# A change to a kernel

A Trainium2 kernel in Tile for eight cores. Each change is traced through the code before it is run; then its result is given, and at the end why.

## The inputs

From the reference program:

~~~python
kernel_name = 'mk_decoder_postln_d1_seqx_r8_197fe4'
~~~

The reference program's inputs, by name, type and shape, before any split over the cores:

~~~text
x: bfloat16 [16, 56, 256]
ctx_1024: bfloat16 [16, 1500, 128]
L0_attn_Wq: bfloat16 [16, 256, 16]
L0_attn_bq: bfloat16 [16, 16]
L0_attn_Wk: bfloat16 [16, 256, 16]
L0_attn_bk: bfloat16 [16, 16]
L0_attn_Wv: bfloat16 [16, 256, 16]
L0_attn_bv: bfloat16 [16, 16]
L0_attn_Wo: bfloat16 [256, 256]
L0_attn_bo: bfloat16 [256]
L0_xattn_Wq: bfloat16 [256, 2048]
L0_xattn_Wk: bfloat16 [128, 2048]
L0_xattn_Wv: bfloat16 [128, 2048]
L0_xattn_Wo: bfloat16 [2048, 256]
L0_xattn_gq: bfloat16 [128]
L0_xattn_gk: bfloat16 [128]
L0_ffn_proj1: bfloat16 [1024, 256]
L0_ffn_proj1_bias: bfloat16 [1024]
L0_ffn_proj2: bfloat16 [256, 1024]
L0_ffn_proj2_bias: bfloat16 [256]
L0_ffn_gate_w: bfloat16 [256, 8]
~~~

## The kernel

This version passes the check below. Parts that the changes do not touch are left out, as marked.

~~~python
import ml_dtypes
import numpy as np
import concourse.bass as bass
import concourse.tile as tile
from concourse import mybir
F32 = mybir.dt.float32
BF16 = mybir.dt.bfloat16
AF = mybir.ActivationFunctionType
OP = mybir.AluOpType
AX = mybir.AxisListType
H = 16
Q = 56
NB = 2
NEG = -3.0e38
ROWS = ("core_a", "core_b", "hbm")
GROUP = [list(range(8))]
def input_shard_spec():
    return {
        "x": (ROWS, None, None),
        "ctx_1024": (ROWS, None, None),
    }
def tables():
    p = np.arange(128)
    ident = np.eye(128)
    causal = np.where((np.arange(64)[None, :] <= (p % 64)[:, None]) & (np.arange(64)[None, :] < Q), 0.0, NEG)
    quad = ((p // 16) % 4)[:, None] == np.arange(4)[None, :]
    half = (p // 64)[:, None] == np.arange(2)[None, :]
    return np.concatenate([ident, causal, quad, half], axis=1).astype(ml_dtypes.bfloat16)
class Psum:
    def __init__(self, make, pool):
        self.pools = pool if isinstance(pool, tuple) else None
        self.pool = pool[0] if self.pools else pool
        self.make, self.tile, self.users, self.slot = make, None, 0, None
    def __call__(self):
        if self.tile is None:
            self.tile = self.make(self.pool)
        return self.tile
class Plan:
    HOP, SLACK, SELF, EPS = 0.19, 0.3, 0.09, 0.06
    margin = 0.2
    def __init__(self, slots, start):
        self.ops, self.slots, self.start = [], {k: [start] * n for k, n in slots.items()}, start
    def op(self, alts, fn=None, after=(), use=(), pri=0.0, at=0.0, tag=None):
        if isinstance(alts, tuple):
            alts = [(alts[0], alts[1], fn)]
        o = dict(
            choices=alts,
            after=[a for a in after if a is not None and a["end"] is None],
            use=list(use),
            base=pri,
            at=at,
            tag=tag,
            end=None,
            eng=None,
        )
        self.ops.append(o)
        return o
    def keep_warm(self, out):
        last, more = None, []
        for c in out:
            if c[3]["eng"] == "pe":
                if last is not None and any(a <= last < b for a, b in self.windows):
                    n = int((c[0] - last - self.margin) / 0.06)
                    if n > 0:
                        more.append((last + 0.001, -1, lambda n=n: self.filler(n), c[3]))
                last = c[3]["end"]
        return sorted(out + more, key=lambda c: c[:2])
    def run(self, variants=((None, 1.5),)):
        if len(variants) > 1:
            variants = [min(variants, key=lambda v: self.simulate(*v)[0])]
        self.end, out = self.simulate(*variants[0])
        for c in self.keep_warm(out):
            c[2]()
    def simulate(self, shift, ahead):
        free = {e: self.start for e in ("pe", "act", "dve", "pool")}
        slots = {k: list(v) for k, v in self.slots.items()}
# ... lines 77 to 88 left out
        def settle(o, eng, end):
            o["eng"], o["end"] = eng, end
            for u in o["use"]:
                u.users -= 1
                u.last = max(u.last, end)
                if u.users == 0 and u.slot is not None:
                    slots[u.pool].append(u.last + self.HOP)
            for k in o["kids"]:
                k["left"] -= 1
                if k["left"] == 0:
                    admit(k)
# ... lines 100 to 153 left out
        return max(free.values()), out
def mm(*cols):
    return sum(max(0.022, c / 2350.0) for c in cols)
def t_act(n, psum=True, ptr=0):
    return 0.000833 * n + (0.051 if psum else 0.093) + 0.093 * ptr
def t_dve(n, rate=1.04):
    return 0.00104 / 1.04 * rate * n + 0.07
def kernel(tc: tile.TileContext, ins: dict, outs: list) -> None:
    nc = tc.nc
    ins = {k: v[tuple(slice(None) for _ in v.shape)] for k, v in ins.items()}
    out = outs[0][:, :, :]
    pe, act, dve, pool, sp = nc.tensor, nc.scalar, nc.vector, nc.gpsimd, nc.sync
# ... lines 166 to 173 left out
    ):
        P = Plan({"kp": 5, "av": 2}, 8.8)
        def wt(name, shape, dt=BF16):
            return W.tile(shape, dt, name=name)
        def kp(name, shape, dt=F32, pool="kp"):
            return Psum(lambda p: {"kp": KP, "av": AV}[p].tile(shape, dt, name=name, tag=p), pool)
        def st(name, shape, dt, bufs):
            box = []
            def get():
                if not box:
                    box.append(S.tile(shape, dt, name=name, tag=name, bufs=bufs))
                return box[0]
            return get
        tab = wt("tab", [128, 198])
        ctxn = wt("ctxn", [128, NB, 12, 130])
        wk = wt("wk", [128, H * 128])
        wv = wt("wv", [128, H * 128])
# ... lines 191 to 193 left out
        p1T = wt("p1T", [128, 2, 1024])
        p2T = wt("p2T", [128, 8, 256])
        sq_w = wt("sq_w", [128, H, 2, 16])
        sk_w = wt("sk_w", [128, H, 2, 16])
# ... lines 198 to 200 left out
        names = ("L0_attn_bq", "L0_attn_bk", "L0_attn_bv", "L0_attn_bo", "L0_xattn_gq", "L0_xattn_gk",
                 "L0_ffn_proj1_bias", "L0_ffn_proj2_bias")
        sizes = (256, 256, 256, 256, 128, 128, 1024, 256)
        row = {n: wt("r_" + n, [1, s]) for n, s in zip(names, sizes)}
        idle = wt("idle", [128, 512])
        ones = wt("ones", [128, 128])
        cx = ins["ctx_1024"]
        ctxT = wt("ctxT", [128, NB, 1536])
        tailT = wt("tailT", [128, NB, 16])
        def ld_ctx(eng, b):
            eng.dma_start(ctxn[:, b, 0:11, 0:128], cx[b][0:1408, :].rearrange("(t p) c -> p t c", p=128))
            eng.dma_start(ctxn[0:92, b, 11, 0:128], cx[b][1408:1500, :])
        def ld_ctxT(eng, b, lo, hi):
            eng.dma_start(ctxT[:, b, lo : min(hi, 1488)], cx[b][lo : min(hi, 1488), :], transpose=True)
            if hi == 1500:
                eng.dma_start(tailT[:, b, :], cx[b][1484:1500, :], transpose=True)
# ... lines 217 to 219 left out
        def ld_row(eng, nm):
            n = ins[nm]
            n = n.rearrange("h d -> (h d)") if len(n.shape) == 2 else n
            eng.dma_start(row[nm][:], n.rearrange("(o e) -> o e", o=1))
        with tc.manual_schedule():
            dve.memset(x_in[:], 0.0)
            dve.memset(ones[:], 1.0)
            dve.memset(idle[:], 0.0)
            act.dma_start(x_in[0:Q, :], ins["x"][0])
# ... lines 229 to 235 left out
            act.dma_start(wk[:, 0:1024], ins["L0_xattn_Wk"][:, 0:1024])
            act.preload_act_table_set("natural_log_exp_and_others")
            sp.dma_start(sv_w[:], so_d["v"])
            sp.dma_start(wk[:, 1024:2048], ins["L0_xattn_Wk"][:, 1024:2048])
# ... lines 240 to 248 left out
            ld_ctxT(sp, 1, 0, 1500)
            ld_ctx(sp, 1)
            sp.dma_start(wv[:], ins["L0_xattn_Wv"])
            sp.dma_start(wo[:], ins["L0_xattn_Wo"].rearrange("(h p) e -> p h e", p=128))
            sp.dma_start(p1T[:], ins["L0_ffn_proj1"], transpose=True)
            sp.dma_start(p2T[:], ins["L0_ffn_proj2"], transpose=True)
        AT = dict(x=11.9, tab=11.4, sq=12.9, sk=13.8, wk0=15.3, c00=14.6, sv=16.2, wk1=17.0, c01=17.7, so=18.1,
                  wkT=18.8, wq0=20.4, wq1=22.0, c02=22.8, n0=25.0, c10=26.5, c11=26.5, c12=26.5, n1=28.6,
                  wv=30.1, wo=33.4, p1=36.0, p2=38.0, bias=15.0)
        ident = tab[:, 0:128]
        causal = tab[:, 128:192]
        quad = tab[:, 192:196]
        half = tab[:, 196:198]
        epsk = wt("epsk", [128, 1], F32)
        dve.memset(epsk[:], 128.0e-5)
        eps1 = wt("eps1", [128, 1], F32)
        dve.memset(eps1[:], 1.0e-5)
        pool.memset(ctxn[:, :, :, 128:130], 1.0)
        x2 = wt("x2", [128, 256])
        dve.memset(x2[:], 0.0)
        def rsqrt_op(dst, src, bias, n, scale=1.0, **kw):
            def go():
                tmp = S.tile([128, n], F32, name="ln_tmp", tag="ln_tmp")
                act.activation(tmp[:], src(), AF.Ln, bias=bias, scale=scale)
                act.activation(dst(), tmp[:], AF.Exp, scale=-0.5)
            return P.op(("act", 2 * t_act(n) + 0.1), go, **kw)
        def copy_op(dst, src, n, bf16, **kw):
            return P.op(
                [
                    ("dve", t_dve(n, 0.52 if bf16 else 1.04), lambda: dve.tensor_copy(dst(), src())),
                    ("act", t_act(n), lambda: act.copy(dst(), src())),
                ],
                **kw,
            )
        def layernorm_ops(r, dst, p0, n, after, use, pri):
            sl = slice(p0, p0 + n)
            stt = st("st", [128, 6], F32, 3)
            mv = st("mv", [128, 2], F32, 3)
            lt = st("lt", [128, 1], F32, 3)
            rstd = st("rstd", [128, 1], F32, 3)
            def stats():
                dve.bn_stats(stt()[sl], r())
                dve.bn_aggr(mv()[sl], stt()[sl])
            def root():
                act.activation(lt()[sl], mv()[sl, 1:2], AF.Ln, bias=eps1[sl])
                act.activation(rstd()[sl], lt()[sl], AF.Exp, scale=-0.5)
            mid = st("mid", [128, 256], F32, 3)
            a = P.op(("dve", 0.48), stats, after=after, use=use, pri=pri)
            a_r = P.op(("act", 0.42), root, after=[a], pri=pri)
            a = P.op(
                ("dve", 0.4),
                lambda: dve.tensor_scalar(mid()[sl], r(), mv()[sl, 0:1], None, op0=OP.subtract),
                after=[a],
                use=use,
                pri=pri,
            )
            return P.op(
                ("dve", 0.25),
                lambda: dve.tensor_scalar(dst, mid()[sl], rstd()[sl], None, op0=OP.mult),
                after=[a, a_r],
                pri=pri,
            )
        warm = kp("warm", [128, 512], pool="av")
        def warm_up():
            for _ in range(6):
                pe.matmul(warm()[:], lhsT=ones[:], rhs=idle[:], start=True, stop=True)
        P.op(("pe", 2.4), warm_up, use=[warm], pri=-20, at=9.2)
        X = -10.0
        tp = kp("tp", [128, 2, 128], BF16)
        def x_transpose():
            for c in range(2):
                pe.transpose(tp()[:, c, :], x_in[:].rearrange("t (p j) -> t j p", j=2)[:, c, :], ident)
        a_tp = P.op(("pe", mm(128, 128)), x_transpose, use=[tp], pri=X, at=max(AT["x"], AT["tab"]))
        xT = wt("xT", [128, 2, 128])
        a_xT = P.op(("dve", 0.2), lambda: dve.tensor_copy(xT[:], tp()[:]), after=[a_tp], use=[tp], pri=X)
        xT2 = wt("xT2", [128, 2, NB, 2, 64])
        a_xT2 = P.op(
            ("pool", 1.1),
            lambda: pool.tensor_copy(
                xT2[:].rearrange("p c b r k -> p (c b) r k"),
                xT[:].rearrange("p c (b k) -> p (c b) k", b=NB).unsqueeze(2).to_broadcast([128, 4, 2, 64]),
            ),
            after=[a_xT],
# ... lines 332 to 334 left out
        def masked(u):
            pe.matmul(
                s_ps[u]()[:],
                lhsT=ident,
                rhs=causal.unsqueeze(1).to_broadcast([128, 8, 64]),
                start=True,
                stop=False,
                skip_group_check=True,
            )
        a_mask = [
            P.op(("pe", mm(512)), lambda u=u: masked(u), use=[s_ps[u]], pri=X, at=AT["tab"]) for u in range(2)
        ]
        qkw = [wt(f"qkw{i}", [128, 2, H, 16]) for i in range(2)]
        a_w = []
        for i, (raw, key) in enumerate(((sq_w, "sq"), (sk_w, "sk"))):
            src, dst = raw[:].rearrange("p h j d -> p j h d"), qkw[i]
            a_w.append(
                P.op(
                    [
                        ("dve", 0.2, lambda s=src, d=dst: dve.tensor_copy(d[:], s)),
                        ("act", 0.52, lambda s=src, d=dst: act.copy(d[:], s)),
                    ],
                    pri=X,
# ... lines 358 to 361 left out
        def project(i):
            for m in range(2):
                for c in range(2):
                    pe.matmul(
# ... lines 366 to 368 left out
                        start=(c == 0),
                        stop=False,
                    )
                pe.matmul(
                    qk_ps[i]()[:, m, :],
                    lhsT=row[("L0_attn_bq", "L0_attn_bk")[i]][:, 128 * m : 128 * m + 128],
                    rhs=ones[0:1, :],
                    start=False,
                    stop=True,
                )
        a_qk = [
            P.op(("pe", mm(*[128] * 6)), lambda i=i: project(i), after=[a_xT, a_w[i]], use=[qk_ps[i]], pri=X)
            for i in range(2)
        ]
        qT = wt("qT", [128, 2, 128])
        a_qT = P.op(
            ("act", t_act(256)),
            lambda: act.activation(qT[:], qk_ps[0]()[:], AF.Copy, scale=0.25),
            after=[a_qk[0]],
            use=[qk_ps[0]],
            pri=X,
        )
        kbd = wt("kbd", [128, 2, NB, 4, 64])
        quad32 = wt("quad32", [128, 4], F32)
        a_q32 = P.op(("act", 0.1), lambda: act.copy(quad32[:], quad), pri=X, at=AT["tab"])
        def spread_k():
            for m in range(2):
                dve.tensor_mul(
                    kbd[:, m, :, 0:2],
                    qk_ps[1]()[:, m, :].rearrange("p (b k) -> p b k", b=NB).unsqueeze(2).to_broadcast([128, NB, 2, 64]),
                    quad[:, 0:2].unsqueeze(1).unsqueeze(3).to_broadcast([128, NB, 2, 64]),
                )
        def spread_k2():
            for j in range(2, 4):
                act.activation(
                    kbd[:, :, :, j, :].rearrange("p m b k -> p (m b) k"),
                    qk_ps[1]()[:].rearrange("p m (b k) -> p (m b) k", b=NB),
                    AF.Copy,
                    scale=quad32[:, j : j + 1],
                )
# ... lines 409 to 418 left out
        def scores(u):
            for m in range(2):
                for b in range(NB):
                    pe.matmul(
                        s_ps[u]()[64 * b : 64 * b + 64, 4 * m : 4 * m + 4, :],
                        lhsT=qT[64 * u : 64 * u + 64, m, 64 * b : 64 * b + 64],
                        rhs=kbd[64 * u : 64 * u + 64, m, b],
                        start=False,
                        stop=True,
                        skip_group_check=True,
                    )
        def prob_t(u, ps):
            for g in range(4):
                pe.transpose(ps()[:, g, :], prob[u][:, 2 * g : 2 * g + 2, :], ident)
        def weigh(u):
            for g in range(4):
                pair = 4 * (g // 2) + 2 * u + g % 2
                for b in range(NB):
                    pe.matmul(
                        y_ps()[64 * b : 64 * b + 64, pair, :],
                        lhsT=pT[u][:, g, 64 * b : 64 * b + 64],
                        rhs=vbd[:, b, pair, :],
                        start=True,
                        stop=True,
                    )
# ... lines 444 to 472 left out
        def project_v():
            for b in range(NB):
                for c in range(2):
                    pe.matmul(
                        v_ps()[:, b, :],
                        lhsT=xT2[:, c, b].rearrange("p r k -> p (r k)"),
                        rhs=sv_w[:, :, c, :],
                        start=(c == 0),
                        stop=False,
                    )
                pe.matmul(v_ps()[:, b, :], lhsT=ones[0:1, :], rhs=row["L0_attn_bv"][:], start=False, stop=True)
        def spread_v():
            dve.tensor_mul(
                vbd[:, :, :, 0:32].rearrange("p b g (r d) -> p (b g) r d", r=2),
                v_ps()[:].rearrange("p b (g r d) -> p (b g) r d", g=8, r=2),
                half.unsqueeze(1).unsqueeze(3).to_broadcast([128, 16, 2, 16]),
            )
# ... lines 490 to 504 left out
        def mean():
            dve.reciprocal(rs[:], y_ps()[:, :, 32:34])
            dve.tensor_mul(
                y[:],
                y_ps()[:, :, 0:32].rearrange("p g (r d) -> p g r d", r=2),
                rs[:].unsqueeze(3).to_broadcast([128, 8, 2, 16]),
            )
        a = P.op(("dve", 0.6), mean, after=a_y, use=[y_ps], pri=X)
        yt_ps = kp("yt_ps", [128, 2, 128], BF16)
        def y_transpose():
            for m in range(2):
                pe.transpose(yt_ps()[:, m, :], y[:, 4 * m : 4 * m + 4], ident)
# ... lines 517 to 519 left out
        o_ps = kp("o_ps", [128, 256])
        def project_o(part):
            if part == 0:
                pe.matmul(o_ps()[:], lhsT=ident, rhs=x_in[:], start=True, stop=False)
                pe.matmul(o_ps()[:], lhsT=ones[0:1, :], rhs=row["L0_attn_bo"][:], start=False, stop=False)
            else:
                for m in range(2):
                    pe.matmul(o_ps()[:], lhsT=yT[:, m, :], rhs=so_w[:, m, :], start=False, stop=(m == 1))
# ... lines 528 to 532 left out
        def x1_transpose():
            for c in range(2):
                pe.transpose(x1t_ps()[:, c, :], x1[:, 128 * c : 128 * c + 128], ident)
        a = P.op(("pe", mm(128, 128)), x1_transpose, after=[a_x1], use=[x1t_ps], pri=X)
        x1T = wt("x1T", [128, 2, 128])
        a_x1T = P.op(("dve", 0.2), lambda: dve.tensor_copy(x1T[:], x1t_ps()[:]), after=[a], use=[x1t_ps], pri=X)
# ... lines 539 to 545 left out
        def bound():
            dve.tensor_reduce(gmax[:], g2r[:], axis=AX.X, op=OP.max, apply_absolute_value=True)
            dve.tensor_scalar(flag[:], gmax[:], 5.0, None, op0=OP.is_gt)
        a = P.op(
            ("dve", 0.2),
            lambda: dve.tensor_mul(g2r[:], row["L0_xattn_gq"][:], row["L0_xattn_gk"][:]),
            at=16.0,
        )
# ... lines 554 to 560 left out
        a_g2 = P.op(("dve", 0.07), lambda: dve.tensor_copy(g2[:], g2_ps()[:]), after=[a], use=[g2_ps])
        qp = wt("qp", [128, NB, H, Q])
        gather8 = wt("gather8", [128, 8, 128])
        spread8 = wt("spread8", [128, 8, 128])
# ... lines 565 to 567 left out
        P.op(
            ("pool", 1.0),
            lambda: pool.tensor_copy(spread8[:], ident[:, 0:128:16].unsqueeze(2).to_broadcast([128, 8, 128])),
            at=AT["tab"] + 1.5,
            pri=-1.0,
        )
        def queries(b, g, pri):
            q_ps = kp("q_ps", [128, 8, Q])
            qs = st("qs", [128, 8, Q], BF16, 4)
            qr = st("qr", [128, 8, Q], BF16, 4)
            rq = st("rq", [128, Q], BF16, 4)
            m_ps = kp("m_ps", [128, 9, Q])
            rqb = st("rqb", [128, 8 * Q], BF16, 4)
            qp_ps = kp("qp_ps", [128, 8, Q])
            def proj():
                for i in range(8):
                    h = 8 * g + i
                    for c in range(2):
                        pe.matmul(
                            q_ps()[:, i, :],
                            lhsT=wq[:, c, 128 * h : 128 * h + 128],
                            rhs=x1T[:, c, 64 * b : 64 * b + Q],
                            start=(c == 0),
                            stop=(c == 1),
                        )
            def fold():
                for i in range(8):
                    pe.matmul(qp_ps()[:, i], lhsT=wkT[:, 8 * g + i, :], rhs=qr()[:, i, :], start=True, stop=True)
            a0 = P.op(("pe", mm(*[56] * 16)), proj, after=[a_x1T], use=[q_ps], pri=pri, at=AT["wq1"])
            a = P.op(("act", t_act(448)), lambda: act.activation(qs()[:], q_ps()[:], AF.Square), after=[a0], use=[q_ps], pri=pri)
            a1 = P.op(("dve", t_dve(448)), lambda: dve.tensor_scalar(qr()[:], q_ps()[:], g2[:], None, op0=OP.mult), after=[a0, a_g2], use=[q_ps], pri=pri)
            def lengths():
                for i in range(8):
                    pe.matmul(m_ps()[:, 8, :], lhsT=gather8[:, i, :], rhs=qs()[:, i, :], start=(i == 0), stop=(i == 7))
            def spread():
                for i in range(8):
                    pe.matmul(m_ps()[:, i, :], lhsT=spread8[:, i, :], rhs=rq()[:], start=True, stop=True)
            a = P.op(("pe", mm(*[56] * 8)), lengths, after=[a], use=[m_ps], pri=pri)
            a = rsqrt_op(lambda: rq()[:], lambda: m_ps()[:, 8, :], eps1[:], Q, scale=1.0 / 128, after=[a], use=[m_ps], pri=pri)
            a = P.op(("pe", mm(*[56] * 8)), spread, after=[a], use=[m_ps], pri=pri)
            a = copy_op(
                lambda: rqb()[:], lambda: m_ps()[:, 0:8].rearrange("p a b -> p (a b)"), 448, False, after=[a], use=[m_ps], pri=pri
            )
            a1 = P.op(("pe", mm(*[56] * 8)), fold, after=[a1], use=[qp_ps], pri=pri)
            return P.op(
                ("dve", t_dve(448)),
                lambda: dve.tensor_mul(
# ... lines 615 to 621 left out
            )
        a_qp = {(b, g): queries(b, g, X + 1 if b == 0 else 4.2) for b in range(NB) for g in range(2)}
        def blk_cols(blk):
            return 512 if blk % 3 < 2 else 476
        def tile_rows(tt):
            return 128 if tt < 11 else 92
        def ctx_ready(blk, pri):
            b, k = divmod(blk, 3)
            if k < 2:
                return None
            return P.op(
                ("pool", 0.1),
                lambda: pool.tensor_copy(ctxT[:, b, 1488:1500], tailT[:, b, 4:16]),
                pri=-40,
                at=AT[f"c{b}{k}"],
            )
        ss_all = SSP.tile([128, 512], F32, name="ss_all")
        dve.memset(ss_all[:], 1.0)
        ss_ps = ss_all[:, 0:384].rearrange("p (a t h) -> p a t h", a=6, t=4)
        rk = wt("rk", [128, 6, 4, H], F32)
        final = wt("final", [128, 256])
        def norms(blk, pri):
            a_ct = ctx_ready(blk, pri)
            b, k = divmod(blk, 3)
            n = blk_cols(blk)
            done = []
            for h in range(H):
                ps = kp("k_ps", [128, 512], pool=("av", "kp") if blk < 2 else "kp")
                sq = st("sq", [128, 512], BF16, 14)
                kc = st("kc", [128, 512], BF16, 5)
                pick = {}
                def proj(h=h, ps=ps):
                    pe.matmul(
                        ps()[:, 0:n],
                        lhsT=wk[:, 128 * h : 128 * h + 128],
                        rhs=ctxT[:, b, 512 * k : 512 * k + n],
                        start=True,
                        stop=True,
                    )
                def by_act(ps=ps, sq=sq):
                    act.activation(sq()[:, 0:n], ps()[:, 0:n], AF.Square)
                def by_dve(ps=ps, kc=kc):
                    dve.tensor_copy(kc()[:, 0:n], ps()[:, 0:n])
                def by_pool(sq=sq, kc=kc):
                    pool.tensor_mul(sq()[:, 0:n], kc()[:, 0:n], kc()[:, 0:n])
                def reduce(h=h, sq=sq):
                    for t in range(4):
                        m = tile_rows(4 * k + t)
                        pe.matmul(
                            ss_ps[0:m, blk, t, h : h + 1],
                            lhsT=sq()[:, 128 * t : 128 * t + m],
                            rhs=ones[:, 0:1],
                            start=True,
                            stop=True,
                        )
                a = P.op(("pe", mm(512)), proj, after=[a_ct], use=[ps], pri=pri + h / 16, at=max(AT["wk0" if h < 8 else "wk1"], AT[f"c{b}{k}"]))
                e = P.op([("act", t_act(503), by_act), ("dve", t_dve(503), by_dve, None)], after=[a], use=[ps], pri=pri + h / 16)
                a = P.op(lambda e=e, f=by_pool: [("pool", 1.09, f)] if e["eng"] == "dve" else [], after=[e], pri=pri + h / 16)
                done.append(P.op(("pe", 0.085), reduce, after=[a], pri=pri + h / 16 - 0.2))
            return rsqrt_op(
                lambda: rk[:, blk].rearrange("p a b -> p (a b)"),
                lambda: ss_ps[:, blk].rearrange("p a b -> p (a b)"),
                epsk[:],
                64,
                after=done,
                pri=pri - 0.3,
            )
        def weighted(b, av, tt, pr):
            m = tile_rows(tt)
            for i in range(7):
                w_ = pr()[0:m, 128 * i : 128 * i + 128]
                if i < 6:
                    parts = [(av[i // 3], 129 * (i % 3), 0, 129)]
                else:
                    parts = [(av[0], 387, 0, 125), (av[1], 387, 125, 129)]
                for a_, at, lo, hi in parts:
                    pe.matmul(
                        a_()[:, at : at + hi - lo],
                        lhsT=w_,
                        rhs=ctxn[0:m, b, tt, lo:hi],
                        start=(tt == 0 and i % 3 == 0 and i < 6),
                        stop=(tt == 11),
                        skip_group_check=True,
                    )
        def attend(blk, av, a_rk, last, pri):
            b = blk // 3
            for t in range(4):
                tt = 4 * (blk % 3) + t
                m = tile_rows(tt)
                sc = st("sc", [128, H, Q], F32, 3)
                pr = st("pr", [128, H * Q], BF16, 5)
                both = []
                for g in range(2):
                    ps = kp("st_ps", [128, 8, Q])
                    def score(g=g, tt=tt, m=m, ps=ps):
                        pe.matmul(
                            ps()[0:m],
                            lhsT=ctxT[:, b, 128 * tt : 128 * tt + m],
                            rhs=qp[:, b, 8 * g : 8 * g + 8, :],
                            start=True,
                            stop=True,
                        )
                    def scale(g=g, t=t, m=m, ps=ps, sc=sc):
                        dve.tensor_mul(
                            sc()[0:m, 8 * g : 8 * g + 8],
                            ps()[0:m],
                            rk[0:m, blk, t, 8 * g : 8 * g + 8].unsqueeze(2).to_broadcast([m, 8, Q]),
                        )
                    a = P.op(("pe", mm(448)), score, after=[a_rk, a_qp[b, g]], use=[ps], pri=pri, tag=12 * b + tt)
                    both.append(P.op(("dve", t_dve(448)), scale, after=[a], use=[ps], pri=pri, tag=12 * b + tt))
                a = P.op(
                    ("act", t_act(896, False)),
                    lambda sc=sc, pr=pr, m=m: act.activation(pr()[0:m], sc()[0:m].rearrange("p a b -> p (a b)"), AF.Exp),
                    after=both,
                    pri=pri, tag=12 * b + tt,
                )
                last = P.op(("pe", mm(*[129] * 7) + 0.01), lambda tt=tt, pr=pr: weighted(b, av, tt, pr), after=[a, last], use=av, pri=pri, tag=12 * b + tt)
            return last
        def attend_shifted(b, av):
            def scaled(tt):
                blk, t, m = 3 * b + tt // 4, tt % 4, tile_rows(tt)
                sc = S.tile([128, H, Q], F32, name="sc", tag="sc", bufs=3)
                for g in range(2):
                    ps = KP.tile([128, 8, Q], F32, name="sf_ps", tag="kp")
                    pe.matmul(
                        ps[0:m],
                        lhsT=ctxT[:, b, 128 * tt : 128 * tt + m],
                        rhs=qp[:, b, 8 * g : 8 * g + 8, :],
                        start=True,
                        stop=True,
                    )
                    dve.tensor_mul(
                        sc[0:m, 8 * g : 8 * g + 8],
                        ps[0:m],
                        rk[0:m, blk, t, 8 * g : 8 * g + 8].unsqueeze(2).to_broadcast([m, 8, Q]),
                    )
                return sc[0:m].rearrange("p a b -> p (a b)"), m
            top = wt(f"top{b}", [128, H * Q], F32)
            dve.memset(top[:], -3.0e38)
            for tt in range(12):
                sc, m = scaled(tt)
                dve.tensor_max(top[0:m], top[0:m], sc)
            topb = S.tile([128, H * Q], BF16, name="topb", tag="topb", bufs=1)
            dve.tensor_copy(topb[:], top[:])
            tt_ps = KP.tile([128, 7, 128], BF16, name="tt_ps", tag="kp")
            for i in range(7):
                pe.transpose(tt_ps[:, i, :], topb[:, 128 * i : 128 * i + 128], ident)
            m32 = S.tile([128, 7], F32, name="m32", tag="m32", bufs=1)
            dve.tensor_reduce(m32[:], tt_ps[:], axis=AX.X, op=OP.max)
            mrep = S.tile([128, 7, 128], BF16, name="mrep", tag="mrep", bufs=1)
            dve.tensor_copy(mrep[:], m32[:].unsqueeze(2).to_broadcast([128, 7, 128]))
            for i in range(7):
                mb_ps = KP.tile([128, 128], F32, name="mb_ps", tag="kp")
                pe.matmul(mb_ps[:], lhsT=mrep[:, i, :], rhs=ident, start=True, stop=True)
                dve.tensor_copy(top[:, 128 * i : 128 * i + 128], mb_ps[:])
            for tt in range(12):
                sc, m = scaled(tt)
                dve.tensor_sub(sc, sc, top[0:m])
                pr = S.tile([128, H * Q], BF16, name="pr", tag="pr", bufs=5)
                act.activation(pr[0:m], sc, AF.Exp)
                weighted(b, av, tt, lambda pr=pr: pr)
        PARTS = ((0, 6), (6, 11), (11, 16))
        def values(b, av, last, pri):
            p0 = 64 * b
            rows_ = slice(p0, p0 + Q)
            an = st("an", [128, 7, 128], BF16, 2)
            rd = st("rd", [128, 7], F32, 2)
            aT = st("aT", [128, H * Q], BF16, 2)
            oT = st("oT", [128, H, Q], BF16, 2)
            def v(k):
                return av[k]()[:, 0:387].rearrange("p (n c) -> p n c", c=129)
            def recip():
                for k in range(2):
                    dve.reciprocal(rd()[:, 3 * k : 3 * k + 3], v(k)[:, :, 128])
                dve.reciprocal(rd()[:, 6:7], av[1]()[:, 390:391])
            def norm(k):
                dve.tensor_mul(
                    an()[:, 3 * k : 3 * k + 3, :],
                    v(k)[:, :, 0:128],
                    rd()[:, 3 * k : 3 * k + 3].unsqueeze(2).to_broadcast([128, 3, 128]),
                )
            def norm6():
                dve.tensor_scalar(an()[:, 6, 0:125], av[0]()[:, 387:512], rd()[:, 6:7], None, op0=OP.mult)
            def norm1():
                for i in range(3, 6):
                    act.activation(an()[:, i, :], v(1)[:, i - 3, 0:128], AF.Copy, scale=rd()[:, i : i + 1])
                act.activation(an()[:, 6, 125:128], av[1]()[:, 387:390], AF.Copy, scale=rd()[:, 6:7])
            a_r = P.op(("dve", 0.25), recip, after=[last], use=av, pri=pri)
            n0 = P.op(("dve", t_dve(384)), lambda: norm(0), after=[a_r], use=av, pri=pri)
            n6 = P.op(("dve", t_dve(125) + 0.1), norm6, after=[a_r], use=av, pri=pri)
            n1 = P.op(("act", 0.9), norm1, after=[a_r], use=av, pri=pri)
            at_ps = [kp("at_ps", [128, 3, 128], BF16), kp("at_ps", [128, 4, 128], BF16)]
            def trans(k):
                for i in range(3 + k):
                    pe.transpose(at_ps[k]()[:, i, :], an()[:, 3 * k + i, :], ident)
            a0 = P.op(("pe", mm(*[128] * 3)), lambda: trans(0), after=[n0], use=[at_ps[0]], pri=pri)
            a1 = P.op(("pe", mm(*[128] * 4)), lambda: trans(1), after=[n1, n6], use=[at_ps[1]], pri=pri)
            a0 = copy_op(lambda: aT()[:, 0:384], lambda: at_ps[0]()[:].rearrange("p a b -> p (a b)"), 384, True, after=[a0], use=[at_ps[0]], pri=pri)
            a1 = copy_op(lambda: aT()[:, 384:896], lambda: at_ps[1]()[:].rearrange("p a b -> p (a b)"), 512, True, after=[a1], use=[at_ps[1]], pri=pri)
            a_o = []
            for lo, hi in PARTS:
                ps = kp("ot_ps", [128, hi - lo, Q])
                def head(lo=lo, hi=hi, ps=ps):
                    for h in range(lo, hi):
                        pe.matmul(
                            ps()[:, h - lo, :],
                            lhsT=wv[:, 128 * h : 128 * h + 128],
                            rhs=aT()[:, Q * h : Q * h + Q],
                            start=True,
                            stop=True,
                        )
                a = P.op(("pe", mm(*[64] * (hi - lo))), head, after=[a0] + ([a1] if hi > 6 else []), use=[ps], pri=pri, at=AT["wv"])
                a_o.append(copy_op(lambda lo=lo, hi=hi: oT()[:, lo:hi], lambda ps=ps: ps()[:], Q * (hi - lo), False, after=[a], use=[ps], pri=pri))
            xt = kp("xot_ps", [128, 2, Q])
            xo = kp("xo_ps", [128, 256])
            xoT = st("xoT", [128, 2, Q], BF16, 2)
            def resid():
                pe.matmul(xo()[rows_], lhsT=ident[:, p0 : p0 + Q], rhs=x1[:], start=True, stop=False, skip_group_check=True)
            def out_proj(lo, hi):
                for h in range(lo, hi):
                    for c in range(2):
                        pe.matmul(
                            xt()[:, c, :],
                            lhsT=wo[:, h, 128 * c : 128 * c + 128],
                            rhs=oT()[:, h, :],
                            start=(h == 0 and c == 0),
                            stop=(h == 15),
                            skip_group_check=True,
                        )
            def back():
                for c in range(2):
                    pe.matmul(
                        xo()[rows_, 128 * c : 128 * c + 128],
                        lhsT=xoT()[:, c, :],
                        rhs=ident,
                        start=False,
                        stop=True,
                        skip_group_check=True,
                    )
            a = None
            for (lo, hi), o_ in zip(PARTS, a_o):
                a = P.op(("pe", mm(*[64] * (2 * (hi - lo)))), lambda lo=lo, hi=hi: out_proj(lo, hi), after=[a, o_], use=[xt], pri=pri, at=AT["wo"])
            a = P.op(("dve", t_dve(112)), lambda: dve.tensor_copy(xoT()[:], xt()[:]), after=[a], use=[xt], pri=pri)
            a_r = P.op(("pe", mm(256)), resid, after=[a0], use=[xo], pri=pri)
            a = P.op(("pe", mm(128, 128)), back, after=[a, a_r], use=[xo], pri=pri)
            return layernorm_ops(lambda: xo()[rows_], x2[rows_], p0, Q, [a], [xo], pri), a
        def ffn(parts):
            after, ahead = [p_[0] for p_ in parts], [p_[1] for p_ in parts]
            X = -30
            xt_ps = kp("xt_ps", [128, 2, 128], BF16)
            x2T = S.tile([128, 2, 128], BF16, name="x2T", tag="x2T")
            hT = S.tile([128, 8, 128], BF16, name="hT", tag="hT")
            def trans():
                for c in range(2):
                    pe.transpose(xt_ps()[:, c, :], x2[:, 128 * c : 128 * c + 128], ident)
            a = a_x2t = P.op(("pe", mm(128, 128)), trans, after=after, use=[xt_ps], pri=X)
            a_t = P.op(("dve", 0.2), lambda: dve.tensor_copy(x2T[:], xt_ps()[:]), after=[a], use=[xt_ps], pri=X)
            a_h = []
            for g in range(2):
                ps = kp("h_ps", [128, 4, 128])
                def bias(g=g, ps=ps):
                    for i in range(4):
                        j = 4 * g + i
                        pe.matmul(
                            ps()[:, i, :],
                            lhsT=row["L0_ffn_proj1_bias"][:, 128 * j : 128 * j + 128],
                            rhs=ones[0:1, :],
                            start=(i == 0),
                            stop=False,
                            skip_group_check=True,
                        )
                def up(g=g, ps=ps):
                    for i in range(4):
                        j = 4 * g + i
                        for c in range(2):
                            pe.matmul(
                                ps()[:, i, :],
                                lhsT=p1T[:, c, 128 * j : 128 * j + 128],
                                rhs=x2T[:, c, :],
                                start=False,
                                stop=(c == 1),
                                skip_group_check=True,
                            )
                a = P.op(("pe", mm(*[128] * 4)), bias, after=ahead, use=[ps], pri=X)
                a = P.op(("pe", mm(*[128] * 8)), up, after=[a, a_t], use=[ps], pri=X)
                a_h.append(
                    P.op(
                        ("act", t_act(512)),
                        lambda g=g, ps=ps: act.activation(hT[:, 4 * g : 4 * g + 4, :], ps()[:], AF.Gelu),
                        after=[a],
                        use=[ps],
                        pri=X,
                    )
                )
            P.op(("act", 1.3), lambda: act.preload_act_table_set("natural_log_exp_and_others"), after=a_h, pri=X)
            f_ps = kp("f_ps", [128, 256])
            def bias2():
                pe.matmul(f_ps()[:], lhsT=ones[0:1, :], rhs=row["L0_ffn_proj2_bias"][:], start=True, stop=False)
            def resid():
                pe.matmul(f_ps()[:], lhsT=ident, rhs=x2[:], start=False, stop=False)
            def down(g):
                for j in range(4 * g, 4 * g + 4):
                    pe.matmul(f_ps()[:], lhsT=hT[:, j, :], rhs=p2T[:, j, :], start=False, stop=(j == 7))
            a = P.op(("pe", mm(256)), bias2, after=ahead, use=[f_ps], pri=X)
            a = P.op(("pe", mm(256)), resid, after=after + [a, a_x2t], use=[f_ps], pri=X)
            for g in range(2):
                a = P.op(("pe", mm(*[256] * 4)), lambda g=g: down(g), after=[a, a_h[g]], use=[f_ps], pri=X)
            layernorm_ops(lambda: f_ps()[:], final[:], 0, 128, [a], [f_ps], X)
        a_rk = [norms(blk, 1.0 + blk) for blk in range(6)]
        av = [kp(f"av{k}", [128, 512], pool="av") for k in range(2)]
        last = None
        for blk in range(3):
            last = attend(blk, av, a_rk[blk], last, 1.0)
        x2_0 = values(0, av, last, 3.0)
        av2 = [kp(f"av{k}", [128, 512], pool="av") for k in range(2)]
        last = None
        for blk in range(3, 6):
            last = attend(blk, av2, a_rk[blk], last, 1.0)
        def filler(n):
            for _ in range(n):
                pe.matmul(ss_all[:, 384:512], lhsT=ones[:], rhs=idle[:, 0:128], start=True, stop=True)
        unsafe = []
        def read_flag():
            unsafe.append(nc.values_load(flag[0:1, 0:1], skip_runtime_bounds_check_because="only compared with 0"))
        P.op(("pool", 0.1), read_flag, after=[a_flag], at=50.0, pri=-40)
        behind = []
        mark = wt("mark", [1, 1])
        P.op(("pool", 0.06), lambda: behind.append(pool.memset(mark[:], 0.0)), at=60.0, pri=-40)
        ffn([x2_0, values(1, av2, last, -20)])
        P.filler, P.windows = filler, [(9.0, 24.0), (80.0, 200.0)]
        engines = {getattr(mybir.EngineType, n) for n in ("PE", "Activation", "DVE", "Pool")}
        with tc.manual_schedule(engines=engines):
            rng = np.random.default_rng(7)
            variants = [
                (lambda j, a=a, r=r: (a + r * j) / 16, ahead)
                for a in (20, 30, 40, 50)
                for r in (1.4, 1.9, 2.4, 2.9)
                for ahead in (1.0, 1.6, 2.4)
            ]
            for _ in range(80):
                at_ = rng.uniform(15, 55) + rng.uniform(1.2, 3.2) * np.arange(24) + rng.uniform(-4, 4, 24)
                variants.append((lambda j, at_=at_: at_[j] / 16, rng.uniform(0.8, 2.6)))
            P.run(variants)
            end = P.end
            with tc.If(unsafe[0] != 0):
                again = []
                for b in range(NB):
                    attend_shifted(b, av2)
                    P = Plan({"kp": 5, "av": 0}, end)
                    again.append(values(b, av2, None, 0.0))
                    if b == 1:
                        ffn(again)
                    P.filler, P.windows = filler, []
                    P.run()
        every = wt("every", [128, 8, 256])
        tc.hold_ready_signals(GROUP, behind[0].ins)
        with tc.collective(replica_groups=GROUP, shared_outs=[every[:]], sems=1) as cc:
            (recv,) = cc.sems
            cc.remote_dma_broadcast_einops(every[:], final[:], remote_sem=recv, repeat="R p f -> S p R f")
            cc.wait_inc(recv, 16, acquire=[every[:]])
        o4 = out.rearrange("(r b) i e -> b i r e", b=NB)
        for b in range(NB):
            nc.sync.dma_start(o4[b], every[64 * b : 64 * b + Q])
~~~

## The check

Each version is built for the chip and then run in the instruction-level simulator with its race detector on. The run must end, and the outputs must be finite and agree with the reference within bounds. A version can fail by a data race, a semaphore race, a deadlock, NaN or inf, wrong values, a read of memory that it has not written, or a refusal by the build. The simulator fills memory that was never written with NaN and refuses most reads of bytes that still belong to an earlier tile. Tile gives a tile its slot at its first write; tiles of one tag take their slots in the order in which the code first writes them, while other ready work may be reordered; a deadlock over slots is found when the kernel is built.

## Change 1, to the kernel above

~~~diff
--- before.py
+++ after.py
@@ -264,8 +264,9 @@
         eps1 = wt("eps1", [128, 1], F32)
         dve.memset(eps1[:], 1.0e-5)
         pool.memset(ctxn[:, :, :, 128:130], 1.0)
-        x2 = wt("x2", [128, 256])
-        dve.memset(x2[:], 0.0)
+        mhalf = wt("mhalf", [128, 1], F32)
+        dve.memset(mhalf[:], -0.5)
+        x2 = [wt(f"x2{b}", [128, 256]) for b in range(NB)]
         def rsqrt_op(dst, src, bias, n, scale=1.0, **kw):
             def go():
                 tmp = S.tile([128, n], F32, name="ln_tmp", tag="ln_tmp")
@@ -280,7 +281,7 @@
                 ],
                 **kw,
             )
-        def layernorm_ops(r, dst, p0, n, after, use, pri):
+        def layernorm_ops(r, dst, p0, n, after, use, pri, by_pool=False):
             sl = slice(p0, p0 + n)
             stt = st("st", [128, 6], F32, 3)
             mv = st("mv", [128, 2], F32, 3)
@@ -292,9 +293,12 @@
             def root():
                 act.activation(lt()[sl], mv()[sl, 1:2], AF.Ln, bias=eps1[sl])
                 act.activation(rstd()[sl], lt()[sl], AF.Exp, scale=-0.5)
+            def power():
+                pool.tensor_scalar(lt()[sl], mv()[sl, 1:2], 1.0e-5, None, op0=OP.add)
+                pool.tensor_tensor(rstd()[sl], lt()[sl], mhalf[sl], op=OP.pow)
             mid = st("mid", [128, 256], F32, 3)
             a = P.op(("dve", 0.48), stats, after=after, use=use, pri=pri)
-            a_r = P.op(("act", 0.42), root, after=[a], pri=pri)
+            a_r = P.op(("pool", 0.6) if by_pool else ("act", 0.42), power if by_pool else root, after=[a], pri=pri)
             a = P.op(
                 ("dve", 0.4),
                 lambda: dve.tensor_scalar(mid()[sl], r(), mv()[sl, 0:1], None, op0=OP.subtract),
@@ -703,6 +707,7 @@
                         stop=(tt == 11),
                         skip_group_check=True,
                     )
+        exps = []
         def attend(blk, av, a_rk, last, pri):
             b = blk // 3
             for t in range(4):
@@ -735,6 +740,7 @@
                     after=both,
                     pri=pri, tag=12 * b + tt,
                 )
+                exps.append(a)
                 last = P.op(("pe", mm(*[129] * 7) + 0.01), lambda tt=tt, pr=pr: weighted(b, av, tt, pr), after=[a, last], use=av, pri=pri, tag=12 * b + tt)
             return last
         def attend_shifted(b, av):
@@ -864,28 +870,29 @@
             a = P.op(("dve", t_dve(112)), lambda: dve.tensor_copy(xoT()[:], xt()[:]), after=[a], use=[xt], pri=pri)
             a_r = P.op(("pe", mm(256)), resid, after=[a0], use=[xo], pri=pri)
             a = P.op(("pe", mm(128, 128)), back, after=[a, a_r], use=[xo], pri=pri)
-            return layernorm_ops(lambda: xo()[rows_], x2[rows_], p0, Q, [a], [xo], pri), a
-        def ffn(parts):
-            after, ahead = [p_[0] for p_ in parts], [p_[1] for p_ in parts]
-            X = -30
-            xt_ps = kp("xt_ps", [128, 2, 128], BF16)
-            x2T = S.tile([128, 2, 128], BF16, name="x2T", tag="x2T")
-            hT = S.tile([128, 8, 128], BF16, name="hT", tag="hT")
+            return layernorm_ops(lambda: xo()[rows_], x2[b][rows_], p0, Q, [a], [xo], pri, b == 1), a
+        def ffn(b, part, a_pre, X):
+            p0 = 64 * b
+            rows_ = slice(p0, p0 + Q)
+            a_x2, ahead = part
+            xt_ps = kp("xt_ps", [128, 2, Q], BF16)
+            x2T = st("x2T", [128, 2, Q], BF16, 2)
+            hT = st("hT", [128, 8, Q], BF16, 2)
             def trans():
                 for c in range(2):
-                    pe.transpose(xt_ps()[:, c, :], x2[:, 128 * c : 128 * c + 128], ident)
-            a = a_x2t = P.op(("pe", mm(128, 128)), trans, after=after, use=[xt_ps], pri=X)
-            a_t = P.op(("dve", 0.2), lambda: dve.tensor_copy(x2T[:], xt_ps()[:]), after=[a], use=[xt_ps], pri=X)
+                    pe.transpose(xt_ps()[:, c, :], x2[b][rows_, 128 * c : 128 * c + 128], ident[rows_, p0 : p0 + Q])
+            a = a_x2t = P.op(("pe", mm(128, 128)), trans, after=[a_x2], use=[xt_ps], pri=X)
+            a_t = P.op(("dve", 0.15), lambda: dve.tensor_copy(x2T()[:], xt_ps()[:]), after=[a], use=[xt_ps], pri=X)
             a_h = []
             for g in range(2):
-                ps = kp("h_ps", [128, 4, 128])
+                ps = kp("h_ps", [128, 4, Q])
                 def bias(g=g, ps=ps):
                     for i in range(4):
                         j = 4 * g + i
                         pe.matmul(
                             ps()[:, i, :],
                             lhsT=row["L0_ffn_proj1_bias"][:, 128 * j : 128 * j + 128],
-                            rhs=ones[0:1, :],
+                            rhs=ones[0:1, 0:Q],
                             start=(i == 0),
                             stop=False,
                             skip_group_check=True,
@@ -897,36 +904,41 @@
                             pe.matmul(
                                 ps()[:, i, :],
                                 lhsT=p1T[:, c, 128 * j : 128 * j + 128],
-                                rhs=x2T[:, c, :],
+                                rhs=x2T()[:, c, :],
                                 start=False,
                                 stop=(c == 1),
                                 skip_group_check=True,
                             )
-                a = P.op(("pe", mm(*[128] * 4)), bias, after=ahead, use=[ps], pri=X)
-                a = P.op(("pe", mm(*[128] * 8)), up, after=[a, a_t], use=[ps], pri=X)
+                a = P.op(("pe", mm(*[56] * 4)), bias, after=[ahead], use=[ps], pri=X)
+                a = P.op(("pe", mm(*[64] * 8)), up, after=[a, a_t], use=[ps], pri=X)
                 a_h.append(
                     P.op(
-                        ("act", t_act(512)),
-                        lambda g=g, ps=ps: act.activation(hT[:, 4 * g : 4 * g + 4, :], ps()[:], AF.Gelu),
-                        after=[a],
+                        ("act", t_act(4 * Q)),
+                        lambda g=g, ps=ps: act.activation(hT()[:, 4 * g : 4 * g + 4, :], ps()[:], AF.Gelu),
+                        after=[a, *a_pre],
                         use=[ps],
                         pri=X,
                     )
                 )
-            P.op(("act", 1.3), lambda: act.preload_act_table_set("natural_log_exp_and_others"), after=a_h, pri=X)
             f_ps = kp("f_ps", [128, 256])
             def bias2():
-                pe.matmul(f_ps()[:], lhsT=ones[0:1, :], rhs=row["L0_ffn_proj2_bias"][:], start=True, stop=False)
+                pe.matmul(
+                    f_ps()[rows_], lhsT=ones[0:1, 0:Q], rhs=row["L0_ffn_proj2_bias"][:], start=True, stop=False, skip_group_check=True
+                )
             def resid():
-                pe.matmul(f_ps()[:], lhsT=ident, rhs=x2[:], start=False, stop=False)
+                pe.matmul(
+                    f_ps()[rows_], lhsT=ident[rows_, p0 : p0 + Q], rhs=x2[b][rows_], start=False, stop=False, skip_group_check=True
+                )
             def down(g):
                 for j in range(4 * g, 4 * g + 4):
-                    pe.matmul(f_ps()[:], lhsT=hT[:, j, :], rhs=p2T[:, j, :], start=False, stop=(j == 7))
-            a = P.op(("pe", mm(256)), bias2, after=ahead, use=[f_ps], pri=X)
-            a = P.op(("pe", mm(256)), resid, after=after + [a, a_x2t], use=[f_ps], pri=X)
+                    pe.matmul(
+                        f_ps()[rows_], lhsT=hT()[:, j, :], rhs=p2T[:, j, :], start=False, stop=(j == 7), skip_group_check=True
+                    )
+            a = P.op(("pe", mm(256)), bias2, after=[ahead], use=[f_ps], pri=X)
+            a = P.op(("pe", mm(256)), resid, after=[a_x2, a, a_x2t], use=[f_ps], pri=X)
             for g in range(2):
                 a = P.op(("pe", mm(*[256] * 4)), lambda g=g: down(g), after=[a, a_h[g]], use=[f_ps], pri=X)
-            layernorm_ops(lambda: f_ps()[:], final[:], 0, 128, [a], [f_ps], X)
+            layernorm_ops(lambda: f_ps()[rows_], final[rows_], p0, Q, [a], [f_ps], X, True)
         a_rk = [norms(blk, 1.0 + blk) for blk in range(6)]
         av = [kp(f"av{k}", [128, 512], pool="av") for k in range(2)]
         last = None
@@ -947,7 +959,10 @@
         behind = []
         mark = wt("mark", [1, 1])
         P.op(("pool", 0.06), lambda: behind.append(pool.memset(mark[:], 0.0)), at=60.0, pri=-40)
-        ffn([x2_0, values(1, av2, last, -20)])
+        a_pre = [P.op(("act", 1.3), lambda: act.preload_act_table_set("gelu_and_others"), after=exps, pri=-5)]
+        x2_1 = values(1, av2, last, -20)
+        ffn(0, x2_0, a_pre, -15)
+        ffn(1, x2_1, a_pre, -30)
         P.filler, P.windows = filler, [(9.0, 24.0), (80.0, 200.0)]
         engines = {getattr(mybir.EngineType, n) for n in ("PE", "Activation", "DVE", "Pool")}
         with tc.manual_schedule(engines=engines):
@@ -964,13 +979,10 @@
             P.run(variants)
             end = P.end
             with tc.If(unsafe[0] != 0):
-                again = []
                 for b in range(NB):
                     attend_shifted(b, av2)
                     P = Plan({"kp": 5, "av": 0}, end)
-                    again.append(values(b, av2, None, 0.0))
-                    if b == 1:
-                        ffn(again)
+                    ffn(b, values(b, av2, None, 0.0), [], -30)
                     P.filler, P.windows = filler, []
                     P.run()
         every = wt("every", [128, 8, 256])
~~~

### Trace

1. Hunks in order.
 - Setup: adds `mhalf` [128,1] F32, memset to -0.5. One `x2` becomes two tiles `x20` and `x21`, and `dve.memset(x2[:], 0.0)` goes.
 - `layernorm_ops`: gains `by_pool`, with `power()` on GpSimd touching `lt`, `mv`, `rstd`, `mhalf`.
 - `attend`: collects the 24 exp ops in `exps`.
 - `values`: writes `x2[b][rows_]`; batch 1 uses Pool for the root.
 - `ffn`: runs per batch with 56 columns. It touches `xt_ps`, `h_ps`, `f_ps` (tag kp), `x2T`, `hT` (bufs 2) and `final[rows_]`.
 - Call site: the table preload of `gelu_and_others` comes after all exps, then two `ffn` calls.
 - `tc.If` branch: `ffn` runs once per batch with an empty `a_pre`.

2. `x2` without its memset. Does anything read rows 56..63 or 120..127 of it? The layernorm writes rows 0..55 of `x2[0]` and 64..119 of `x2[1]`. Readers are `x2[b][rows_, 128 * c : 128 * c + 128]` in `trans` and `rhs=x2[b][rows_]` in `resid`. Both stay within the written rows.

3. Transposes. For b=1, the input is x2[1][64:120, 128 columns], the identity is ident[64:120, 64:120] (a 56 by 56 unit matrix), and the output is xt_ps[:, c, 0:56] in bf16. Rows start at partition 64 on both operands. Each run is 56 elements, even, and starts at byte 0 or 112, both multiples of 4, so the pairwise 2-byte writes described on the Trainium skill's PSUM page land at their own addresses. `x2T` [128,2,56] is then fully written by the copy.

4. `h_ps` accumulation. The bias at i=0 uses start=True and clears the bank's bits on all four quadrants; i=1..3 find clear bits and overwrite. `up` adds c=0 and c=1 for each i. Size is 4*56*4 = 896 bytes, one bank. Gelu reads all 224 columns, all written. `hT` [128,8,56] is filled by g=0 (0..3) and g=1 (4..7), and `down(g)` waits on `a_h[g]`.

5. `f_ps`. `bias2` uses K=1, M=56 and starts at rows 0 or 64; start=True clears that bank on the written quadrants only. `resid` and eight `down` matmuls add. The layernorm reads `f_ps()[rows_]`, all written.
 Could two row tiles meet in one bank? For b=1, `bias2` uses array row 0 while `resid` uses rows 64..119, and both write the same bank. `resid` is listed after `[a_x2, a, a_x2t]`, so it comes after `bias2` on the PE queue. `bias2` needs only `ahead`, while `a_x2` needs bn_stats, the Pool root and two DVE steps after `ahead`, about 1.3 to 1.5 us by the plan's own costs. The two are thus apart in time if the plan issues `bias2` when ready. That depends on the omitted part of `simulate`, so it remains a lesser doubt. For b=0, row 0 lies inside rows 0..55, so the row groups overlap.

6. `power()`. `pool.tensor_scalar(lt, mv, 1e-5, add)` and `pool.tensor_tensor(rstd, lt, mhalf, pow)` use SBUF operands only, as GpSimd must. `mv` is written by `bn_aggr` before, and `mhalf` by the memset. (var + 1e-5)^-0.5 equals exp(-0.5 ln(var + eps)). The two consecutive Pool instructions read the same partitions, hence the same Q7 core. The Trainium skill does not say whether pow is among GpSimd's elementwise operators; nothing printed denies it.

7. Table sets. `a_pre` follows all 24 exps. The batch 0 root still uses Ln and Exp on ScalarE and may fall after the preload. The skill's ScalarE page says that a compiler pass puts a load before each activation that needs one, so the cost is time. In the branch, Exp then Gelu meet the same pass.

8. Slots. Can `ffn(0)` starve the attends? `h_ps` twice and `f_ps` once can be held until the Gelu, which waits for every exp: 3 of 5 kp slots. Transients such as `xt_ps`, `m_ps` and `st_ps` each drain without needing another slot of that tag while held; `xo_ps`/`xot_ps` do need one, but those of batch 0 precede `ahead`. Two slots still turn over for scores. Batch 1's `values` needs `last`, thus all exps, so the Gelus can run by then. No cycle shows among these.

9. The branch. `ffn(b, values(...), [], -30)` runs after the new `Plan` is bound to `P`, so the ops land in that plan, and `P.run()` is called per batch. `final[rows_]` gets rewritten there by batch, with both batches done before the collective.

10. `final`. Who writes all 128 rows? It is created by `final = wt("final", [128, 256])`, with no memset beside it and none added. Earlier, one layernorm wrote `final[:], 0, 128`. Now the two calls write `final[rows_]`:
 - b=0: rows 0..55.
 - b=1: rows 64..119.
 Rows 56..63 and 120..127, 16 rows of 512 bytes, have no writer. All omitted regions precede the creation of `final`, apart from none after it, and both branch paths also write `rows_` only.

11. Reader of `final`: `cc.remote_dma_broadcast_einops(every[:], final[:], ...)` takes all 128 partitions. So the broadcast reads 16 partitions never written, which hold the simulator's NaN, and copies them to eight slices of `every` on each core. The outputs come from `every[64 * b : 64 * b + Q]`, rows 0..55 and 64..119, so no NaN reaches an output. The values are therefore right, but the read itself is of unwritten memory, which the check names as a failure. It happens on every schedule. Only a simulator that lets a DMA carry those bytes unexamined would let it through.

12. Weighing. Arithmetic, operands, slots and waits of the split hold in the printed lines. The row-tile pair in `f_ps` remains a lesser doubt. The certain fault is the broadcast of `final[:]` with rows 56..63 and 120..127 unwritten. The forecast is a failure by a read of never-written memory, with some doubt because the stray rows are dropped before the output.

Verdict before the run: it reads memory that it has not written, or goes out of bounds (chance of passing: 33 in 100).

### Result

The version read memory that it had not written, or went out of bounds.

~~~text
concourse.bass_interp.WorkerFailure: Worker process crashed during simulation: 6 (exit code 1), 7 (exit code 1)
Worker 6 raised RuntimeError: Attempt to read data for sbuf tensor final_228 (id: 67) accessed memory that's partially uninitialized
(The other workers' errors are in this exception's `raised`, and on stderr.)
~~~

## Trying a fix

Steps 10 and 11 of the trace already found this fault. The message's `final_228` is the tile `final`, and "partially uninitialized" fits rows 56..63 and 120..127, which no `final[rows_]` write covers while the broadcast takes `final[:]`. Workers 6 and 7 raised it. A repair must write those rows once, before both layernorms.

~~~diff
--- before.py
+++ after.py
@@ -645,4 +645,5 @@
         rk = wt("rk", [128, 6, 4, H], F32)
         final = wt("final", [128, 256])
+        dve.memset(final[:], 0.0)
         def norms(blk, pri):
             a_ct = ctx_ready(blk, pri)
~~~

The memset on `final` writes all 128 rows before the plan runs, so the broadcast finds no unwritten byte in either arm; the layernorms later overwrite rows 0..55 and 64..119. It adds no space and no slot, and stands beside the memset of `ss_all`. `x2[b]` is read only in `rows_`. The remaining risk is a second fault hidden behind the read, such as the row tiles of `bias2` and `resid` in `f_ps`, or wrong values. Chance of passing: 85 in 100.

The patched version passed the check.

The run confirms that the memset cures the refused read. The patched version was not run on a chip. It keeps the whole change and adds one write of `final`. Two phrases go too far. "Workers 6 and 7 raised it": the printed error is worker 6's, and worker 7 is listed only with exit code 1. "A repair must write those rows": a broadcast limited to the written rows would also avoid the read.

## Why change 1 failed

The deciding rule comes from the check: a broadcast's read of memory never written, like this one's, is refused, whether or not its bytes are used later. Before the change one `layernorm_ops(lambda: f_ps()[:], final[:], 0, 128, ...)` wrote all 128 partitions, and that protected the broadcast. The stores take only `every[64 * b : 64 * b + Q]`. By the code a chip would give the same outputs with leftover bytes in the other rows (not run on a chip).

The trace in hindsight. Steps 10 and 11 decided the case, and they hold: one lists the rows written, the other matches them to the full-tile read. Step 11 also rightly saw that the NaN rows are dropped before the store, so the fault is the read itself. Step 6 left open whether GpSimd takes `pow`, and step 8 argued about slots without the omitted lines of `simulate`: the patched version has both and passed, so neither the build nor Tile's slot check objects. Step 6 is also loose in speaking of "the same Q7 core": 56 partitions span four cores. Both instructions start at the same partition, so of `lt` each core reads only what it wrote itself; what orders the two is the wait that Tile adds for `lt`, and with it the step's conclusion holds. The row-tile doubt of step 5 over `f_ps` is in the patched version too; the check raised nothing there, which settles nothing about the chip.

To carry over. When a change splits one full-tile write into per-batch row ranges, list the rows left without a writer and compare them with every whole-tile read that remains, such as a broadcast of `final[:]`, even if the extra rows are dropped later.
